# A change to a kernel

A Trainium2 kernel in raw Bass. Each change is traced through the code before it is run; then its result is given, and at the end why.

## The inputs

From the reference program:

~~~python
kernel_name = 'mk_flamingo_gated_d1_seqx_r2_c4f081'
~~~

The reference program's inputs, by name, type and shape:

~~~text
x: float32 [8, 100, 1024]
ctx_512: float32 [8, 722, 256]
g_xattn: float32 [1]
g_ffn: float32 [1]
L0_xattn_Wq: float32 [1024, 1024]
L0_xattn_Wkv_expand: float32 [2048, 256]
L0_xattn_Wout: float32 [1024, 1024]
L0_ffn_w1: float32 [4096, 1024]
L0_ffn_w2: float32 [1024, 4096]
~~~

## The kernel

This version passes the check below. Parts that the changes do not touch are left out, as marked.

~~~python
from contextlib import ExitStack
import concourse.bass as bass
from concourse import mybir
F32 = mybir.dt.float32
BF16 = mybir.dt.bfloat16
F8 = mybir.dt.float8e4
F16 = mybir.dt.float16
I16 = mybir.dt.int16
I32 = mybir.dt.int32
ALU = mybir.AluOpType
ACT = mybir.ActivationFunctionType
AX = mybir.AxisListType
P = 128
B, S, H = 8, 100, 1024
L = 256
HD = 64
F = 4096
N = B * S
HALF = N // 2
HB = B // 2
KC = H // P
LC = L // P
FC = F // P
LN_EPS = 1e-5
Q_EPS = 1e-5
Q_MAX = 127.0
NEG = -3.0e38
TINY = 1e-30
EXPONENT = 0x7F800000
TOP = 2.0 ** 14
XN_SCALE = 2.0 ** 10
NSTAGE = 4
NTILE = FC
NWI = 4
NJOB = 2 * KC
HG = 4
HSLOTS = FC + HG
NHI = 4
LAG = 3
NGROUP = 4 * KC
def flamingo_layer(nc, x_tok, x_t, ctx_t, wq, wkv, wv, wout, w1, w2, g_attn, g_ffn, out_t):
    with ExitStack() as ctx:
        def sb(name, shape, dt):
            return ctx.enter_context(nc.sbuf_tensor(name, shape, dt))
        def sem(name):
            return ctx.enter_context(nc.semaphore(name))
        def sems(names):
            return [sem(name) for name in names.split()]
        region_x = sb("region_x", [P, KC * N], F32)
        xn_T = region_x[:].bitcast(F16).rearrange("p (s c t) -> p s c t", s=2, c=KC)
# ... lines 51 to 71 left out
        xi_rows = region_h[0:S, HB * H:HB * H + H].bitcast(I16).rearrange("p (r f) -> p r f", r=2)
        xb_rows = region_h[0:S, HB * H + H:HB * H + 2 * H].bitcast(BF16).rearrange("p (r f) -> p r f", r=2)
        hq_a = region_h[:].bitcast(BF16).rearrange("p (j t) -> p j t", j=FC)
        hq = [hq_a, hq_b]
        NSM = 4
        region_q = sb("region_q", [P, KC * N // 2], F32)
        sm = region_q[0:S, 0:NSM * HALF].rearrange("p (r b k) -> p r b k", r=NSM, b=HB)
        pT = region_q[0:S, NSM * HALF:(NSM + 2) * HALF].rearrange("p (r t) -> p r t", r=2)
        xq_T = region_q[:].bitcast(BF16).rearrange("p (c t) -> p c t", c=KC)
        region_c = sb("region_c", [P, LC * N], F32)
        ctx_sb = region_c[:].rearrange("p (c t) -> p c t", c=LC)
        d_bc = region_c[:, 0:N].rearrange("p (r t) -> p r t", r=2)
        s_bc = region_c[:, N:N + HALF]
        run = region_c[:, N + HALF:N + 2 * HALF]
        stage = sb("stage", [P, NSTAGE, H], F32)
        h_more = stage[:, 1:3, :].rearrange("p r m -> p (r m)")[:, 0:HG * HALF].rearrange("p (s t) -> p s t", s=HG)
        e_bc = stage[:, 0, 0:2 * HALF].rearrange("p (r t) -> p r t", r=2)
        region_i = sb("region_i", [P, NWI * H], I16)
        wint = region_i[:].rearrange("p (r m) -> p r m", r=NWI)
        hint = region_i[:, 0:NHI * HALF].rearrange("p (r t) -> p r t", r=NHI)
        y_sb = region_i[:, NHI * HALF:(NHI + 4) * HALF].bitcast(F32).rearrange("p (r t) -> p r t", r=2)
        run4 = sb("run4", [P, HALF], F32)
        region_d = sb("region_d", [P, 2 * HALF], F32)
        diag = region_d[0:S, :].rearrange("p (r t) -> p r t", r=2)
        peaks = region_d[:, 0:2 * P].rearrange("p (r m) -> p r m", r=2)
        ident = sb("ident", [P, P], F32)
        ident_b = sb("ident_b", [P, P], BF16)
        ones = sb("ones", [P, P], F32)
        mask = sb("mask", [S, HB, S], BF16)
        bn = sb("bn", [S, B, 2, 6], F32)
        mv = sb("mv", [S, B, 2], F32)
        sums = sb("sums", [S, 2, B], F32)
        scratch = region_aw[0:S, LC * H:LC * H + H]
        tiny = sb("tiny", [S, 8, B], F32)
        minus_half = sb("minus_half", [S, HB], F32)
        smax = sb("smax", [S, 2, HB], F32)
        ssum = sb("ssum", [S, 2, HB], F32)
        srcp = sb("srcp", [S, 2, HB], F32)
        gates = sb("gates", [P, 2], F32)
        gt = sb("gt", [P, 2], F32)
        wsum = sb("wsum", [P, 2, NTILE], F32)
        wtot = sb("wtot", [P, 2, 4], F32)
        wm = sb("wm", [P, NJOB + 2], F32)
        wg = sb("wg", [P, NJOB + 2], F32)
        ws = sb("ws", [P, NJOB + 1], F32)
        wi = sb("wi", [P, NJOB + 1], F32)
        bank = [ctx.enter_context(nc.psum_tensor(f"bank{i}", [P, 512], F32)) for i in range(8)]
        x_in = [sem(f"x_in{b}") for b in range(B)]
        ctx_in, g_in = (sem(n) for n in ("ctx_in", "g_in"))
# ... lines 121 to 124 left out
        wout_in = [sem(f"wout_in{r}") for r in range(3)]
        stage_in = [sem(f"stage_in{r}") for r in range(NSTAGE)]
        consts_made, dve_own, pool_own, act_own, gate_done = sems("consts_made dve_own pool_own act_own gate_done")
        ln1_act, ln1_var, ln1_sd, ln1_ready, x_normed = sems("ln1_act ln1_var ln1_sd ln1_ready x_normed")
        x_normed_pool, tr1_done, xn_hi, xn_lo = sems("x_normed_pool tr1_done xn_hi xn_lo")
        wv_in, v_ws, peaks_made, peak_found, ws_done = sems("wv_in v_ws peaks_made peak_found ws_done")
        w_hi, w_lo = sems("w_hi w_lo")
        proj_done, qk_out, v_out, scores_done, max_done = sems("proj_done qk_out v_out scores_done max_done")
        exp_done, rcp_done, normed, p_turned, pT_out, pv_done = sems("exp_done rcp_done normed p_turned pT_out pv_done")
        attn_out, attn_lo = sems("attn_out attn_lo")
        abs_done, mag_done, sums_done, tot_done, scale_done, w_int = sems("abs_done mag_done sums_done tot_done scale_done w_int")
        w_quant, w_sign = sems("w_quant w_sign")
        o_done, x2_out, x2_turned, mean_done, xc_done = sems("o_done x2_out x2_turned mean_done xc_done")
        ln2_var, ln2_root, k_done, xi_done, xb_done = sems("ln2_var ln2_root k_done xi_done xb_done")
        xq_turned, xq_out, d_diag, d_done, d_out = sems("xq_turned xq_out d_diag d_done d_out")
        f1_done, f1_scaled, h_done, run_done, run_turned = sems("f1_done f1_scaled h_done run_done run_turned")
        se_diag, se_done, s_out, h_int, hq_done = sems("se_diag se_done s_out h_int hq_done")
        f2_done, y_scaled, y_added = sems("f2_done y_scaled y_added")
        MEAN_SLOT = 14
        SUM_W1 = (0, "S", 0)
        MAX_V = (NJOB, "M", 0)
        job_slot = {4 * (c - 2): c for c in range(2, KC)} | {9 + 2 * o: KC + o for o in range(KC)}
        slot_units = {-2: [(0, "K", 0), (0, "K", 1), (0, "M", 0), (0, "V", 0), (0, "V", 1)],
                      -1: [(0, "Q", 0), (1, "M", 0), (0, "Q", 1)]}
        for c in range(1, KC):
            s = 4 * (c - 1)
            slot_units[s] = [(c, "K", 0), (c, "K", 1)]
            slot_units[s + 1] = [(c, "Q", 0)]
            slot_units[s + 2] = [(c, "Q", 1)]
            slot_units[s + 3] = [(c, "V", 0), (c, "V", 1)]
        slot_units[MEAN_SLOT].append(SUM_W1)
        slot_units[4 * (KC - 1)] = slot_units.pop(4 * (KC - 1) - 2)
        slot_units[4 * (KC - 1) - 2] = slot_units.pop(4 * (KC - 1) - 3)
        slot_units[2] = [MAX_V] + slot_units[2]
        for s, job in job_slot.items():
            slot_units[s + 1] = [(job, "M", 0)] + slot_units.get(s + 1, [])
        part_of_q = {}
        for c in range(1, KC):
            s = 4 * (c - 1)
            part_of_q[s, (c, "Q", 0)] = range(2)
            if c < KC - 1:
                part_of_q[s + 1, (c, "Q", 0)] = range(2, KC)
                part_of_q[s + 1, (c, "Q", 1)] = range(1)
                part_of_q[s + 2, (c, "Q", 1)] = range(1, KC)
            else:
                part_of_q[s + 1, (c, "Q", 0)] = range(2, 5)
                part_of_q[s + 2, (c, "Q", 0)] = range(5, KC)
        unit_order = [u for s in sorted(slot_units) for u in slot_units[s]]
        NUMBER = {u: n for n, u in enumerate(unit_order)}
        reader = {"K": qk_out, "Q": qk_out, "V": v_out, "S": scale_done, "M": peak_found}
        COPIED = {u: sum(reader[v[1]] is reader[u[1]] for v in unit_order[:n + 1]) for n, u in enumerate(unit_order)}
        HEAD_START = {29: 0, 30: 1, 31: 2}
        def unit_copied(e, unit):
            e.wait_ge(reader[unit[1]], COPIED[unit])
        def projected(e, unit):
            e.wait_ge(proj_done, NUMBER[unit] + 1)
        ORDER = [0, 1] + [job_slot[t] for t in sorted(job_slot)]
        AT = {job: n for n, job in enumerate(ORDER)}
        def job_data(job):
            if job < KC:
                return wq_raw[:, job % 2], wq_p[:, job % 2], wq_in[job % 2], 16 * (job // 2 + 1)
            o = job - KC
            return wout_raw[:, o % 3], wout_p[:, :, o], wout_in[o % 3], 16 * (o // 3 + 1)
        NT = 4 * NTILE
        FIRST_ROUND = MEAN_SLOT + 1
        FFN_SLOT = 47
        def slot_of(n):
            p, k = divmod(n, NTILE)
            if p == 2:
                return 28 + k // 2 if k < 4 else 26 + k if k < 8 else 34 + (k - 8) * 10 // 24
            if p == 3:
                return FFN_SLOT - 2 + k // 2 if k < NSTAGE else FFN_SLOT + k - NSTAGE
            return (2 * k // 5, FIRST_ROUND + 2 * k // 5)[p]
        LOADS = (0, NTILE, 2 * NTILE - NSTAGE, 3 * NTILE - NSTAGE)
        def load_of(n):
            p, k = divmod(n, NTILE)
            return LOADS[p] + k - (NSTAGE if p % 2 else 0)
        def tile_of(k):
            return (k - NSTAGE) % NTILE
        tiles_of = {}
        for n in range(NT):
            tiles_of.setdefault(slot_of(n), []).append(n)
        LAST_SLOT = slot_of(NT - 1)
        def tiles_rounded(s):
            return [n // (2 * NTILE) * NTILE + n % NTILE for n in tiles_of.get(s, []) if n // NTILE % 2]
        def stage_tile(n):
            return stage[:, load_of(n) % NSTAGE, :]
        def stage_wait(e, n):
            e.wait_ge(stage_in[load_of(n) % NSTAGE], 16 * (load_of(n) // NSTAGE + 1))
        def abs_by_dve(t):
            return t % 2 == 1 and slot_of(t // NTILE * NTILE + t) < NGROUP
        def measured(e, t):
            e.wait_ge(mag_done if abs_by_dve(t) else abs_done, sum(abs_by_dve(v) == abs_by_dve(t) for v in range(t + 1)))
        def stage_free(e, n):
            load = load_of(n) - NSTAGE
            if load < 0:
                return
            w, i = divmod(load, 2 * NTILE - NSTAGE)
            if i < NTILE - NSTAGE:
                measured(e, w * NTILE + i)
            else:
                e.wait_ge(w_int, w * NTILE + i - (NTILE - NSTAGE) + 1)
        def by_dve(t):
            return t % 2 == 0 and not NTILE + NSTAGE <= t < NTILE + 24
        def quantised(e, t):
            e.wait_ge(w_quant if by_dve(t) else w_sign, sum(by_dve(v) == by_dve(t) for v in range(t + 1)))
        def all_quantised(e, w):
            last = NTILE * (w + 1) - 1
            quantised(e, last)
            quantised(e, max(t for t in range(last) if by_dve(t) != by_dve(last)))
        def quantised_tile(t):
            w, k = divmod(t, NTILE)
            i = tile_of(k)
            return w1_q[:, i] if w == 0 else w2_q[:, i // 4, i % 4 * KC:(i % 4 + 1) * KC]
        AT_OUTPUT_DVE = {8: [("stats", 0)], 9: [("stats", 1), ("absmax", 0)], 10: [("stats", 2), ("absmax", 1)],
                         11: [("stats", 3), ("var", 0), ("absmax", 2)], 12: [("absmax", 3), ("scales", 0)],
                         13: [("sum", 1)]}
        AT_BLOCK_PE = {1: [("x2", 4)], 5: [("x2", 5)], 9: [("x2", 6)], 14: [("x2", 7)],
                       23: [("xq", 4)], 25: [("xq", 5)], 27: [("xq", 6)], 29: [("xq", 7)], 31: [("d", 1)]}
        AT_BLOCK_DVE = {2: [("stats", 4)], 5: [("absmax", 4)], 6: [("stats", 5)], 9: [("absmax", 5)],
                        10: [("stats", 6)], 13: [("absmax", 6)], 15: [("stats", 7), ("var", 1)], 17: [("absmax", 7)],
                        18: [("scales", 1)], 19: [("cast", 4)], 21: [("cast", 5)], 23: [("cast", 6)],
                        25: [("cast", 7)]}
        AT_BLOCK_ACT = {3: [("centre", 4)], 7: [("centre", 5)], 11: [("centre", 6)], 15: [("centre", 7)],
                        18: [("round", 4)], 20: [("round", 5)], 22: [("round", 6)], 23: [("xq", 4)],
                        24: [("round", 7)], 25: [("xq", 5)], 27: [("xq", 6)], 29: [("xq", 7)], 31: [("d", 1)]}
        def h_slots(q, count=1):
            r = q % (HSLOTS + HG)
            return h_ring[:, r:r + count, :] if r < HSLOTS else h_more[:, r - HSLOTS:r - HSLOTS + count, :]
        block = ctx.enter_context(nc.Block())
        @block.sync
        def _(sp):
            def load_wq(c):
                if c >= 2:
                    sp.wait_ge(w_lo, AT[c - 2] + 1)
                sp.dma_start(wq_raw[:, c % 2], wq[c]).then_inc(wq_in[c % 2], 16)
            def load_wkv(c):
                if c >= 2:
                    projected(sp, (c - 2, "V", 1))
                sp.dma_start(wkv_sb[:, c % 2], wkv[c]).then_inc(wkv_in[c % 2], 16)
            def load_wout(o):
                if o >= 3:
                    sp.wait_ge(w_lo, AT[KC + o - 3] + 1)
                sp.dma_start(wout_raw[:, o % 3], wout[o]).then_inc(wout_in[o % 3], 16)
            def load_tile(n):
                p, k = divmod(n, NTILE)
                if p % 2 and k < NSTAGE:
                    return
                stage_free(sp, n)
                sp.dma_start(stage_tile(n), (w1, w2)[p // 2][tile_of(k) if p % 2 else k])\
                    .then_inc(stage_in[load_of(n) % NSTAGE], 16)
            for b in range(4):
                sp.dma_start(x_rows[:, b, :], x_tok[b]).then_inc(x_in[b], 16)
# ... lines 278 to 286 left out
            sp.dma_start(gates[:, 1:2], g_ffn).then_inc(g_in, 16)
            for n in range(NSTAGE):
                load_tile(n)
            load_wq(2)
            load_wq(3)
            for s in range(LAST_SLOT + 1):
                c, i = s // 4 + 2, s % 4
                if i == 2 and c < KC:
                    load_wkv(c)
                if i == 1 and 4 <= c + 1 < KC:
                    load_wq(c + 1)
                if s >= 9 and s % 2 and (s - 9) // 2 < KC:
                    load_wout((s - 9) // 2)
                if 30 <= s < 34:
                    r = s - 30
                    projected(sp, (KC - 1, "Q", 1))
                    sp.dma_start(x2_T[:, 2 * r:2 * r + 2], x_t[:, 2 * r:2 * r + 2]).then_inc(xT_in[r], 16)
                for n in tiles_of.get(s, []):
                    if n >= NSTAGE:
                        load_tile(n)
            for half in range(2):
# ... lines 308 to 315 left out
        def _(pool):
            pool.memset(ident[:], 0.0).then_inc(pool_own, 1)
            pool.memset(ident_b[:], 0.0).then_inc(pool_own, 1)
            pool.memset(mask[:], 0.0).then_inc(pool_own, 1)
            pool.memset(minus_half[:], -0.5).then_inc(pool_own, 1)
            pool.memset(ones[:], 1.0).then_inc(consts_made, 1)
            pool.wait_ge(pool_own, 4)
            for m in (ident, ident_b):
                pool.affine_select(out=m[:], in_=m[:], compare_op=ALU.not_equal, fill=1.0, base=0,
                                   pattern=[[-1, P]], channel_multiplier=1).then_inc(consts_made, 1)
            pool.affine_select(out=mask[:], in_=mask[:], compare_op=ALU.is_ge, fill=NEG, base=0,
                               pattern=[[0, HB], [-1, S]], channel_multiplier=1).then_inc(consts_made, 1)
            def round_tile(n):
                p, i = divmod(n, NTILE)
                t = p // 2 * NTILE + i
                stage_wait(pool, n)
                if i == 0:
                    pool.wait_ge(scale_done, p // 2 + 1)
                if t >= NWI:
                    quantised(pool, t - NWI)
                nc.gpsimd.tensor_scalar(wint[:, t % NWI, :], stage_tile(n), wtot[:, p // 2, 2:3], 0.0,
                                        ALU.mult, ALU.add).then_inc(w_int, 1)
            def inverse_root(half, var, done):
                hs = slice(half * HB, (half + 1) * HB)
                pool.wait_ge(var, half + 1)
                nc.gpsimd.tensor_tensor(tiny[:, 2, hs], tiny[:, 0, hs], minus_half[:], ALU.pow).then_inc(done, 1)
            def ln1_norm(half):
                pool.wait_ge(ln1_ready, half + 1)
                for b in range(half * HB + 1, (half + 1) * HB, 2):
                    nc.gpsimd.tensor_scalar(x_rows[:, b, :], x_rows[:, b, :], tiny[:, 2, b:b + 1], tiny[:, 6, b:b + 1],
                                            ALU.mult, ALU.add).then_inc(x_normed_pool, 1)
# ... lines 347 to 360 left out
        def _(act):
            def root(dst, src):
                return nc.scalar.activation(dst, src, ACT.Sqrt)
            def ln1_sums(b):
                act.wait_ge(x_in[b], 16)
                if b > 1:
                    act.wait_ge(ln1_act, b // 2)
                nc.scalar.activation(scratch, x_rows[:, b, :], ACT.Copy, accum_out=sums[:, 0, b:b + 1])\
                    .then_inc(act_own, 1)
                act.wait_ge(act_own, b // 2 * 2 + 1)
                nc.scalar.mul(tiny[:, 7, b:b + 1], sums[:, 0, b:b + 1], -1.0 / H).then_inc(act_own, 1)
                act.wait_ge(act_own, b // 2 * 2 + 2)
                nc.scalar.activation(scratch, x_rows[:, b, :], ACT.Square, bias=tiny[:, 7, b:b + 1],
                                     accum_out=sums[:, 1, b:b + 1]).then_inc(ln1_act, 1)
            def ln1_root(half):
                act.wait_ge(ln1_var, half + 1)
                root(tiny[:, 1, half * HB:(half + 1) * HB], tiny[:, 0, half * HB:(half + 1) * HB]).then_inc(ln1_sd, 1)
            def copy_xn(m):
                half, c = divmod(m, KC)
                act.wait_ge(tr1_done, m + 1)
                nc.scalar.copy(xn_T[:, 0, c, half * HALF:(half + 1) * HALF], bank[3 + m % 5][:, 0:HALF])\
                    .then_inc(xn_hi, 1)
            def split_hi(job):
                raw, pair, _, _ = job_data(job)
                act.wait_ge(ws_done, AT[job] + 1)
                if 2 <= job < KC:
                    projected(act, (job - 2, "Q", 1))
                nc.scalar.activation(pair[:, 0], raw, ACT.Copy, scale=ws[:, job:job + 1]).then_inc(w_hi, 1)
            def copy_unit(c, kind, half):
                projected(act, (c, kind, half))
                if c >= 2:
                    act.wait_ge(scores_done, 4 * (c - 1))
                src = bank[NUMBER[c, kind, half] % 3][:, 0:HALF]
                t = slice(half * HALF, (half + 1) * HALF)
                if kind == "K":
                    nc.scalar.copy(k_T[:, c % 2, t], src).then_inc(qk_out, 1)
                else:
                    nc.scalar.activation(q_T[:, c % 2, t], src, ACT.Copy, scale=wi[:, c:c + 1]).then_inc(qk_out, 1)
            def sign_tile(t):
                act.wait_ge(w_int, t + 1)
                nc.scalar.activation(quantised_tile(t), wint[:, t % NWI, :].rearrange("p (k m) -> p k m", k=KC),
                                     ACT.Sign, saturate=False).then_inc(w_sign, 1)
            def abs_tile(n):
                p, i = divmod(n, NTILE)
                stage_wait(act, n)
                if n == 2 * NTILE:
                    all_quantised(act, 0)
                t = p // 2 * NTILE + i
                before = [v for v in range(t) if not abs_by_dve(v)]
                if before:
                    measured(act, before[-1])
                nc.scalar.activation(wint[:, 0, :].bitcast(BF16), stage_tile(n), ACT.Abs, accum_out=wsum[:, p // 2, i:i + 1]).then_inc(abs_done, 1)
# ... lines 413 to 434 left out
            for s in range(NGROUP + 3):
# ... lines 436 to 458 left out
                if 4 <= s < NGROUP + 3 and s % 2 == 0:
# ... lines 460 to 463 left out
                    nc.scalar.activation(attn_T[:, 0, q // 2, (q % 2) * HALF:(q % 2 + 1) * HALF], bank[7][:, 0:HALF],
                                         ACT.Copy, scale=ws[:, NJOB:NJOB + 1]).then_inc(attn_out, 1)
                if s - 2 in job_slot:
                    split_hi(job_slot[s - 2])
# ... lines 468 to 470 left out
            def centre(n):
                act.wait_ge(mean_done, n + 1)
                if n == 0:
                    act.wait_ge(pv_done, NGROUP)
                if n == HB:
                    act.wait_ge(xi_done, HB)
                for t in range(2):
                    ins = nc.scalar.activation(xc_rows[:, n % HB, t * 512:(t + 1) * 512],
                                               bank[3 + 2 * (n % 2) + t][0:S, :], ACT.Identity,
                                               bias=tiny[:, 7, n:n + 1])
                ins.then_inc(xc_done, 1)
            def round_x(n):
                act.wait_ge(k_done, n // HB + 1)
                if n >= 2:
                    act.wait_ge(xb_done, n - 1)
                nc.scalar.activation(xi_rows[:, n % 2, :], xc_rows[:, n % HB, :], ACT.Copy,
                                     scale=tiny[:, 5, n:n + 1]).then_inc(xi_done, 1)
            def copy_xq(n):
                act.wait_ge(xq_turned, n + 1)
                src = bank[7 - n % 2][:, 0:KC * S // 2].bitcast(BF16).rearrange("p (c t) -> p c t", c=KC)
                nc.scalar.copy(xq_T[:, :, n * S:(n + 1) * S], src).then_inc(xq_out, 1)
            def copy_d(half):
                act.wait_ge(d_done, half + 1)
                nc.scalar.copy(d_bc[:, half, :], bank[3][:, 0:HALF]).then_inc(d_out, 1)
            def gelu(half, j):
                q = half * FC + j
                act.wait_ge(f1_scaled, q + 1)
                if q >= HSLOTS + HG:
                    act.wait_ge(h_int, q - HSLOTS - HG + 1)
                elif q == HSLOTS:
                    act.wait_ge(w_int, 2 * NTILE)
                elif q == 0:
                    act.wait_ge(o_done, 2 * KC)
                nc.scalar.activation(h_slots(q)[:, 0], bank[q % 3][:, 0:HALF], ACT.Gelu).then_inc(h_done, 1)
            def cast_h(q):
                act.wait_ge(h_int, q + 1)
                half, j = divmod(q, FC)
                if q == 0:
                    act.wait_ge(xq_turned, B)
                if q == FC:
                    act.wait_ge(f1_done, 2 * FC)
                nc.scalar.copy(hq[half][:, j, :], hint[:, q % NHI, :]).then_inc(hq_done, 1)
            def copy_s(half):
                act.wait_ge(se_done, half + 1)
                if half == 0:
                    act.wait_ge(w_int, 2 * NTILE)
                else:
                    act.wait_ge(h_int, FC)
                nc.scalar.copy(s_bc, bank[3][:, 0:HALF])
                nc.scalar.copy(e_bc[:, half, :], bank[4][:, 0:HALF]).then_inc(s_out, 1)
            ln2 = {"centre": centre, "round": round_x, "xq": copy_xq, "d": copy_d}
            for s in range(NGROUP + 3, FFN_SLOT - 3):
                for n in tiles_of.get(s, []):
                    abs_tile(n)
                if 39 <= s < 39 + HB:
# ... lines 526 to 531 left out
            for j in range(FC):
                gelu(0, j)
                for step, n in AT_BLOCK_ACT.get(j, []):
                    ln2[step](n)
                for t in tiles_rounded(FFN_SLOT + j - 2):
                    if not by_dve(t):
                        sign_tile(t)
            for j in range(FC):
# ... lines 540 to 542 left out
                if j == LAG:
                    copy_s(0)
            for j in range(FC - LAG - 2, FC):
                cast_h(j)
            copy_s(1)
            for j in range(FC):
                cast_h(FC + j)
        @block.vector
        def _(dve):
            count = [0]
            def link(ins):
                count[0] += 1
                ins.then_inc(dve_own, 1)
                dve.wait_ge(dve_own, count[0])
            def inv_root(hs):
                ve, r, t = (tiny[:, i, hs] for i in (0, 2, 3))
                link(nc.vector.tensor_tensor(t, r, r, ALU.mult))
                link(nc.vector.tensor_tensor(t, t, ve, ALU.mult))
                link(nc.vector.tensor_scalar(t, t, -0.5, 1.5, ALU.mult, ALU.add))
                link(nc.vector.tensor_tensor(r, r, t, ALU.mult))
            def largest(job):
                raw, _, arrived, value = job_data(job)
                dve.wait_ge(arrived, value)
                link(nc.vector.tensor_reduce(wm[:, job:job + 1], raw, AX.X, ALU.max, apply_absolute_value=True))
                nc.vector.tensor_scalar(peaks[:, 0, :], ident[:], wm[:, job:job + 1], None, ALU.mult)\
                    .then_inc(peaks_made, 1)
            def find_peak(unit, first, count):
                projected(dve, unit)
                src = bank[NUMBER[unit] % 3][:, 0:count * P].rearrange("p (r m) -> p r m", r=count)
                nc.vector.tensor_reduce(wg[:, first:first + count], src, AX.X, ALU.max).then_inc(peak_found, 1)
                unit_copied(dve, unit)
            def power_below(v):
                link(nc.vector.tensor_scalar(v, v, TINY, None, ALU.max))
                link(nc.vector.tensor_scalar(v.bitcast(I32), v.bitcast(I32), EXPONENT, None, ALU.bitwise_and))
            def scale(job):
                find_peak((job, "M", 0), job, 1)
                g = wg[:, job:job + 1]
                power_below(g)
                link(nc.vector.reciprocal(ws[:, job:job + 1], g))
                if job < KC:
                    nc.vector.tensor_scalar(wi[:, job:job + 1], g, HD ** -0.5 / (TOP * XN_SCALE), None, ALU.mult)
                else:
                    if job == KC:
                        dve.wait_ge(gate_done, 1)
                    link(nc.vector.tensor_scalar(wi[:, job:job + 1], g, 1.0 / TOP, wi[:, NJOB:NJOB + 1],
                                                 ALU.mult, ALU.mult))
                    nc.vector.tensor_tensor(wi[:, job:job + 1], wi[:, job:job + 1], gt[:, 0:1], ALU.mult)
                nc.vector.tensor_scalar(ws[:, job:job + 1], ws[:, job:job + 1], TOP, None, ALU.mult).then_inc(ws_done, 1)
            def split_lo(job):
                raw, pair, _, _ = job_data(job)
                dve.wait_ge(w_hi, AT[job] + 1)
                nc.vector.scalar_tensor_tensor(pair[:, 1], raw, ws[:, job:job + 1], pair[:, 0],
                                               ALU.mult, ALU.subtract).then_inc(w_lo, 1)
            def v_magnitudes():
                dve.wait_ge(ctx_in, 16)
                dve.wait_ge(wv_in, 16)
                nc.vector.tensor_reduce(wm[:, NJOB:NJOB + 1], region_c[:], AX.X, ALU.max, apply_absolute_value=True)
                link(nc.vector.tensor_reduce(wm[:, NJOB + 1:NJOB + 2], wv_all, AX.X, ALU.max,
                                             apply_absolute_value=True))
                for r in range(2):
                    last = nc.vector.tensor_scalar(peaks[:, r, :], ident[:], wm[:, NJOB + r:NJOB + r + 1], None,
                                                   ALU.mult)
                last.then_inc(peaks_made, 1)
            def attn_scale():
                find_peak(MAX_V, NJOB, 2)
                g = wg[:, NJOB:NJOB + 1]
                link(nc.vector.scalar_tensor_tensor(g, g, float(L), wg[:, NJOB + 1:NJOB + 2], ALU.mult, ALU.mult))
                power_below(g)
                link(nc.vector.reciprocal(ws[:, NJOB:NJOB + 1], g))
                nc.vector.tensor_scalar(wi[:, NJOB:NJOB + 1], g, 1.0 / TOP, None, ALU.mult)
                nc.vector.tensor_scalar(ws[:, NJOB:NJOB + 1], ws[:, NJOB:NJOB + 1], TOP, None, ALU.mult)\
                    .then_inc(v_ws, 1)
            def ln1_stats(b):
                dve.wait_ge(x_in[b], 16)
                for t in range(2):
                    last = nc.vector.bn_stats(bn[:, b, t, :], x_rows[:, b, t * 512:(t + 1) * 512])
                link(last)
                link(nc.vector.bn_aggr(mv[:, b, :], bn[:, b, :, :]))
            def ln1_norm(half):
                hs = slice(half * HB, (half + 1) * HB)
                even, odd = (slice(half * HB + i, (half + 1) * HB, 2) for i in range(2))
                nc.vector.tensor_scalar(tiny[:, 7, even], mv[:, even, 0], -1.0, None, ALU.mult)
                nc.vector.tensor_scalar(tiny[:, 0, even], mv[:, even, 1], LN_EPS, None, ALU.add)
                dve.wait_ge(ln1_act, HB // 2 * (half + 1))
                nc.vector.tensor_scalar(tiny[:, 0, odd], sums[:, 1, odd], 1.0 / H, LN_EPS, ALU.mult, ALU.add)\
# ... lines 628 to 630 left out
                inv_root(hs)
                link(nc.vector.tensor_scalar(tiny[:, 2, hs], tiny[:, 2, hs], XN_SCALE, None, ALU.mult))
                nc.vector.tensor_tensor(tiny[:, 6, hs], tiny[:, 7, hs], tiny[:, 2, hs], ALU.mult).then_inc(ln1_ready, 1)
                for b in range(half * HB, (half + 1) * HB, 2):
                    nc.vector.tensor_scalar(x_rows[:, b, :], x_rows[:, b, :], tiny[:, 7, b:b + 1], tiny[:, 2, b:b + 1],
                                            ALU.add, ALU.mult).then_inc(x_normed, 1)
            def xn_low(m):
                half, c = divmod(m, KC)
                t = slice(half * HALF, (half + 1) * HALF)
                dve.wait_ge(xn_hi, m + 1)
                nc.vector.tensor_tensor(xn_T[:, 1, c, t], bank[3 + m % 5][:, 0:HALF], xn_T[:, 0, c, t], ALU.subtract)\
                    .then_inc(xn_lo, 1)
            def copy_v(c, half):
                u = NUMBER[c, "V", half]
                projected(dve, (c, "V", half))
                if c >= 2:
                    dve.wait_ge(pv_done, 4 * (c - 1))
                nc.vector.tensor_copy(v_rows[:, c % 2, half * HB:(half + 1) * HB, :],
                                      bank[u % 3][0:S, :].rearrange("p (b f) -> p b f", b=HB)).then_inc(v_out, 1)
            def clip_tile(t):
                dve.wait_ge(w_int, t + 1)
                nc.vector.tensor_scalar(quantised_tile(t), wint[:, t % NWI, :].rearrange("p (k m) -> p k m", k=KC),
                                        1.0, -1.0, ALU.min, ALU.max, saturate=False).then_inc(w_quant, 1)
            def sum_tile(n):
                p, i = divmod(n, NTILE)
                stage_wait(dve, n)
                nc.vector.tensor_reduce(wsum[:, p // 2, i:i + 1], stage_tile(n), AX.X, ALU.add,
                                        apply_absolute_value=True).then_inc(mag_done, 1)
            def sum_columns(w):
                tiles = range(NTILE * w, NTILE * (w + 1))
                measured(dve, max(t for t in tiles if abs_by_dve(t)))
                measured(dve, max(t for t in tiles if not abs_by_dve(t)))
                nc.vector.tensor_reduce(wtot[:, w, 0:1], wsum[:, w, :], AX.X, ALU.add).then_inc(sums_done, 1)
            def finish_scale(w):
                if w == 0:
                    projected(dve, SUM_W1)
                else:
                    dve.wait_ge(tot_done, 1)
                src = bank[NUMBER[SUM_W1] % 3 if w == 0 else 5]
                link(nc.vector.tensor_scalar(wtot[:, w, 1:2], src[:, 0:1], 1.0 / (F * H), Q_EPS,
                                             ALU.mult, ALU.max))
                link(nc.vector.reciprocal(wtot[:, w, 2:3], wtot[:, w, 1:2]))
                nc.vector.tensor_scalar(wtot[:, w, 3:4], wtot[:, w, 1:2], 1.0 / Q_MAX, None, ALU.mult)\
                    .then_inc(scale_done, 1)
            ln1_stats(0)
# ... lines 676 to 679 left out
            ln1_stats(4)
            scale(0)
            for m in range(3):
                xn_low(m)
# ... lines 684 to 691 left out
            for m in range(KC, 2 * KC):
                xn_low(m)
            scale(1)
            split_lo(1)
            def attn_low(q):
                dve.wait_ge(attn_out, q + 1)
                c, t = q // 2, slice(q % 2 * HALF, (q % 2 + 1) * HALF)
                nc.vector.scalar_tensor_tensor(attn_T[:, 1, c, t], bank[7][:, 0:HALF], ws[:, NJOB:NJOB + 1],
                                               attn_T[:, 0, c, t], ALU.mult, ALU.subtract).then_inc(attn_lo, 1)
            def invert_sums(g):
                dve.wait_ge(exp_done, g + 1)
                if g >= 2:
                    dve.wait_ge(normed, g - 1)
                nc.vector.reciprocal(srcp[:, g % 2, :], ssum[:, g % 2, :]).then_inc(rcp_done, 1)
            for s in range(NGROUP):
                if s:
                    invert_sums(s - 1)
                dve.wait_ge(scores_done, s + 1)
                link(nc.vector.tensor_reduce(smax[:, s % 2, :],
                                             bank[3 + s % 2][0:S, 0:HALF].rearrange("p (b k) -> p b k", b=HB),
                                             AX.X, ALU.max))
                nc.vector.tensor_scalar(smax[:, s % 2, :], smax[:, s % 2, :], -1.0, None, ALU.mult)\
                    .then_inc(max_done, 1)
                for t in tiles_rounded(s - 1):
                    if by_dve(t):
                        clip_tile(t)
                if s >= 5 and s % 2 == 1:
                    attn_low((s - 5) // 2)
                if s == MEAN_SLOT + 1:
                    finish_scale(0)
                for c, kind, half in slot_units.get(s, []):
                    if kind == "V":
                        copy_v(c, half)
                if s == 2:
                    attn_scale()
                if s - 1 in job_slot:
                    scale(job_slot[s - 1])
                if s in job_slot:
                    largest(job_slot[s])
                if s == 1:
                    v_magnitudes()
                if s - 3 in job_slot:
                    split_lo(job_slot[s - 3])
                for n in tiles_of.get(s, []):
                    if n // NTILE % 2 == 0 and abs_by_dve(n // (2 * NTILE) * NTILE + n % NTILE):
                        sum_tile(n)
                if s == MEAN_SLOT - 1:
                    sum_columns(0)
            invert_sums(NGROUP - 1)
            def gated_add(u):
                half, o = divmod(u, KC)
                dve.wait_ge(o_done, u + 1)
                if u < KC and u % 2 == 0:
                    dve.wait_ge(xT_in[u // 2], 16)
                x2 = x2_T[:, o, half * HALF:(half + 1) * HALF]
                nc.vector.scalar_tensor_tensor(x2, bank[u % 3][:, 0:HALF], wi[:, KC + o:KC + o + 1], x2,
                                               ALU.mult, ALU.add)\
                    .then_inc(x2_out, 1)
            def ln2_stats(n):
                dve.wait_ge(x2_turned, n + 1)
                for t in range(2):
                    last = nc.vector.bn_stats(bn[:, n, t, :], bank[3 + 2 * (n % 2) + t][0:S, :])
                link(last)
                link(nc.vector.bn_aggr(mv[:, n, :], bn[:, n, :, :]))
                nc.vector.tensor_scalar(tiny[:, 7, n:n + 1], mv[:, n, 0:1], -1.0, None, ALU.mult).then_inc(mean_done, 1)
            def ln2_absmax(n):
                dve.wait_ge(xc_done, n + 1)
                link(nc.vector.tensor_reduce(tiny[:, 4, n:n + 1], xc_rows[:, n % HB, :], AX.X, ALU.max,
                                             apply_absolute_value=True))
            def ln2_var_step(half):
                hs = slice(half * HB, (half + 1) * HB)
                nc.vector.tensor_scalar(tiny[:, 0, hs], mv[:, hs, 1], LN_EPS, None, ALU.add).then_inc(ln2_var, 1)
            def ln2_scales(half):
                hs = slice(half * HB, (half + 1) * HB)
# ... lines 766 to 768 left out
                link(nc.vector.tensor_tensor(am, am, r, ALU.mult))
                link(nc.vector.tensor_scalar(am, am, Q_EPS, None, ALU.max))
                link(nc.vector.reciprocal(t, am))
                nc.vector.scalar_tensor_tensor(k, t, Q_MAX, r, ALU.mult, ALU.mult).then_inc(k_done, 1)
                link(nc.vector.tensor_scalar(d, am, wtot[0:S, 0, 3:4], None, ALU.mult))
                if half:
                    dve.wait_ge(d_done, 1)
                spread(0, d).then_inc(d_diag, 1)
            def spread(r, v):
                return nc.vector.tensor_tensor(diag[:, r, :].rearrange("p (b k) -> p b k", b=HB),
                                               ident[0:S, 0:S].unsqueeze(1).to_broadcast([S, HB, S]),
                                               v.to_broadcast([S, HB, S]), ALU.mult)
            def cast_x(n):
                dve.wait_ge(xi_done, n + 1)
                if n >= 2:
                    dve.wait_ge(xq_turned, n - 1)
                nc.vector.tensor_copy(xb_rows[:, n % 2, :], xi_rows[:, n % 2, :]).then_inc(xb_done, 1)
# ... lines 786 to 788 left out
            for u in range(2 * KC):
# ... lines 790 to 799 left out
                gated_add(u)
                for step, n in AT_OUTPUT_DVE.get(u, []):
                    ln2[step](n)
            def scale_block(q):
                dve.wait_ge(f1_done, q + 1)
                if q % FC == 0:
                    dve.wait_ge(d_out, q // FC + 1)
                nc.vector.tensor_tensor(bank[q % 3][:, 0:HALF], bank[q % 3][:, 0:HALF], d_bc[:, q // FC, :], ALU.mult)\
                    .then_inc(f1_scaled, 1)
            def run_max(g):
                dve.wait_ge(h_done, HG * (g + 1))
                h = h_slots(HG * g, HG).rearrange("p j t -> p t j")
                if g % (FC // HG) == 0:
                    if g:
                        dve.wait_ge(run_turned, 1)
                    nc.vector.tensor_reduce(run, h, AX.X, ALU.max, apply_absolute_value=True).then_inc(run_done, 1)
                else:
                    link(nc.vector.tensor_reduce(run4[:], h, AX.X, ALU.max, apply_absolute_value=True))
                    dve.wait_ge(run_done, g)
                    nc.vector.tensor_tensor(run, run, run4[:], ALU.max).then_inc(run_done, 1)
            def round_h(q):
                if q % FC == 0:
                    dve.wait_ge(s_out, q // FC + 1)
                if q == 0:
                    all_quantised(dve, 1)
                if q >= NHI:
                    dve.wait_ge(hq_done, q - NHI + 1)
                nc.vector.tensor_tensor(hint[:, q % NHI, :], h_slots(q)[:, 0], s_bc, ALU.mult).then_inc(h_int, 1)
            def h_scales(half):
                dve.wait_ge(run_turned, half + 1)
                am, s, e = (tiny[:, i, 0:HB] for i in (4, 5, 6))
                link(nc.vector.tensor_reduce(am, bank[3][0:S, :].rearrange("p (b f) -> p b f", b=HB), AX.X, ALU.max))
                link(nc.vector.tensor_scalar(am, am, Q_EPS, None, ALU.max))
                link(nc.vector.reciprocal(s, am))
                link(nc.vector.tensor_scalar(s, s, Q_MAX, None, ALU.mult))
                link(nc.vector.tensor_scalar(e, am, wtot[0:S, 1, 3:4], gt[0:S, 1:2], ALU.mult, ALU.mult))
                dve.wait_ge(d_done, 2)
# ... lines 837 to 840 left out
            for q in range(2 * FC):
                scale_block(q)
                if q >= FC + LAG:
                    round_h(q - FC - LAG)
                if q % HG == 0 and q:
                    run_max(q // HG - 1)
                for step, n in AT_BLOCK_DVE.get(q, []):
                    ln2[step](n)
                for t in tiles_rounded(FFN_SLOT + q - 2):
# ... lines 850 to 857 left out
            for u in range(2 * KC):
                if u < KC:
                    for j in range(4 * u - 4, 4 * u) if u < KC - 1 else range(4 * u - 4, FC):
                        if j >= 0:
                            round_h(FC + j)
# ... lines 863 to 871 left out
                nc.vector.tensor_tensor(y, y, x2_T[:, o, half * HALF:(half + 1) * HALF], ALU.add).then_inc(y_added, 1)
        @block.tensor
        def _(pe):
            def turn_x(half):
                pe.wait_ge(consts_made, 4)
                pe.wait_ge(x_normed, HB // 2 * (half + 1))
                pe.wait_ge(x_normed_pool, HB // 2 * (half + 1))
                for c in range(KC):
                    m = half * KC + c
                    if m >= 5:
                        pe.wait_ge(xn_lo, m - 4)
                    for b in range(HB):
                        last = nc.tensor.transpose(bank[3 + m % 5][:, b * S:(b + 1) * S],
                                                   x_rows[:, half * HB + b, c * P:(c + 1) * P], ident[0:S, 0:S])
                    last.then_inc(tr1_done, 1)
            def split_product(out, w, x, ks, first, final):
                for k in ks:
                    wk = [w[:, p, k * P:(k + 1) * P] for p in range(2)]
                    xk = [x[:, p, k] for p in range(2)]
                    for n, (a, b) in enumerate(((0, 0), (0, 1), (1, 0))):
                        last = nc.tensor.matmul(out, wk[a], xk[b], start=(k == first and n == 0),
                                                stop=(k == final and n == 2))
                return last
            def project(c, kind, half, ks=range(KC)):
                u = NUMBER[c, kind, half]
                if u >= 3 and 0 in ks:
                    unit_copied(pe, unit_order[u - 3])
                w = wkv_sb[:, c % 2]
                t = slice(half * HALF, (half + 1) * HALF)
                if kind in "KV":
                    pe.wait_ge(wkv_in[c % 2], 16 * (c // 2 + 1))
                    if c == 0:
                        pe.wait_ge(ctx_in, 16)
                if kind == "S":
                    last = total(0)
                elif kind == "M":
                    pe.wait_ge(peaks_made, COPIED[c, kind, half])
                    count = 2 if c == NJOB else 1
                    last = nc.tensor.matmul(bank[u % 3][:, 0:count * P], ones[:], region_d[:, 0:count * P],
                                            start=True, stop=True)
                elif kind == "K":
                    for k in range(LC):
                        last = nc.tensor.matmul(bank[u % 3][:, 0:HALF], w[:, k, :], ctx_sb[:, k, t],
                                                start=(k == 0), stop=(k == LC - 1))
                elif kind == "V":
                    for b in range(HB):
                        n = half * HB + b
                        for k in range(LC):
                            last = nc.tensor.matmul(bank[u % 3][0:S, b * P:(b + 1) * P],
                                                    ctx_sb[:, k, n * S:(n + 1) * S], w[:, LC + k, :],
                                                    start=(k == 0), stop=(k == LC - 1))
                else:
                    pe.wait_ge(w_lo, AT[c] + 1)
                    if c == 0:
                        pe.wait_ge(xn_lo, KC * (half + 1))
                    last = split_product(bank[u % 3][:, 0:HALF], wq_p[:, c % 2], xn_T[:, :, :, t], ks, 0, KC - 1)
                if KC - 1 in ks:
                    last.then_inc(proj_done, 1)
            def scores(q):
                c, half = divmod(q, 2)
                unit_copied(pe, (c, "Q", half))
                unit_copied(pe, (c, "K", half))
                if q == 0:
                    pe.wait_ge(xn_lo, 2 * KC)
                else:
                    pe.wait_ge(exp_done, 2 * q)
                for h in range(2):
                    nc.tensor.matmul(bank[3 + h][0:S, 0:HALF], ident_b[0:S, 0:S],
                                     mask[:].rearrange("p b k -> p (b k)"), start=True, stop=False)
                for b in range(HB):
                    t = slice((half * HB + b) * S, (half * HB + b + 1) * S)
                    for h in range(2):
                        rows = slice(HD * h, HD * (h + 1))
                        last = nc.tensor.matmul(bank[3 + h][0:S, b * S:(b + 1) * S], q_T[rows, c % 2, t],
                                                k_T[rows, c % 2, t], start=False, stop=(b == HB - 1))
                        if b == HB - 1:
                            last.then_inc(scores_done, 1)
            def turn_p(g):
                pe.wait_ge(normed, g + 1)
                if g >= 2:
                    pe.wait_ge(pT_out, g - 1)
                for b in range(HB):
                    last = nc.tensor.transpose(bank[5 + g % 2][0:S, b * S:(b + 1) * S], sm[:, g % NSM, b, :],
                                               ident[0:S, 0:S])
                last.then_inc(p_turned, 1)
            def weigh_v(q):
                c, half = divmod(q, 2)
                pe.wait_ge(pT_out, 2 * q + 2)
                unit_copied(pe, (c, "V", half))
                if q:
                    pe.wait_ge(attn_lo, q)
                for b in range(HB):
                    for h in range(2):
                        last = nc.tensor.matmul(bank[7][HD * h:HD * (h + 1), b * S:(b + 1) * S],
                                                v_rows[:, c % 2, half * HB + b, HD * h:HD * (h + 1)],
                                                pT[:, h, b * S:(b + 1) * S], start=True, stop=True)
                last.then_inc(pv_done, 2)
            def total(w):
                pe.wait_ge(sums_done, w + 1)
                out = bank[NUMBER[SUM_W1] % 3 if w == 0 else 5]
                return nc.tensor.matmul(out[:, 0:1], ones[:], wtot[:, w, 0:1], start=True, stop=True)
            def out_proj(u, ks=range(KC)):
                half, o = divmod(u, KC)
                if 0 in ks:
                    pe.wait_ge(w_lo, NJOB)
                    if u < 3:
                        pe.wait_ge(v_out, 2 * KC)
                        pe.wait_ge(qk_out, 4 * KC)
                    else:
                        pe.wait_ge(x2_out, u - 2)
                pe.wait_ge(attn_lo, 2 * ks[-1] + 1 + half)
# ... lines 983 to 986 left out
            def turn_x2(n):
                pe.wait_ge(x2_out, KC * (n // HB + 1))
                if n < 2:
                    pe.wait_ge((exp_done, pT_out)[n], NGROUP)
                else:
                    pe.wait_ge(xc_done, n - 1)
                if n == HB:
# ... lines 994 to 996 left out
                for c in range(KC):
                    last = nc.tensor.transpose(bank[3 + 2 * (n % 2) + c // 4][0:S, c % 4 * P:(c % 4 + 1) * P],
                                               x2_T[:, c, n * S:(n + 1) * S], ident[:])
                last.then_inc(x2_turned, 1)
            def turn_xq(n):
                pe.wait_ge(xb_done, n + 1)
                if n == 0:
                    pe.wait_ge(attn_lo, 2 * KC)
                if n >= 2:
                    pe.wait_ge(xq_out, n - 1)
                out = bank[7 - n % 2][:, 0:KC * S // 2].bitcast(BF16)
                for c in range(KC):
                    last = nc.tensor.transpose(out[:, c * S:(c + 1) * S], xb_rows[:, n % 2, c * P:(c + 1) * P],
                                               ident_b[0:S, 0:S])
                last.then_inc(xq_turned, 1)
            def spread_d(half):
                pe.wait_ge(d_diag, half + 1)
                pe.wait_ge(xc_done, HB * (half + 1) - 1)
                nc.tensor.matmul(bank[3][:, 0:HALF], ones[0:S, :], diag[:, 0, :], start=True, stop=True)\
                    .then_inc(d_done, 1)
# ... lines 1017 to 1031 left out
            def turn_run(half):
                pe.wait_ge(run_done, FC // HG * (half + 1))
                pe.wait_ge((d_out, s_out)[half], 2 - half)
                for b in range(HB):
                    last = nc.tensor.transpose(bank[3][0:S, b * P:(b + 1) * P], run[:, b * S:(b + 1) * S], ident[:])
                last.then_inc(run_turned, 1)
            def spread_se(half):
                pe.wait_ge(se_diag, 2 * half + 2)
                nc.tensor.matmul(bank[3][:, 0:HALF], ones[0:S, :], diag[:, 0, :], start=True, stop=True)
                nc.tensor.matmul(bank[4][:, 0:HALF], ones[0:S, :], diag[:, 1, :], start=True, stop=True)\
                    .then_inc(se_done, 1)
# ... lines 1043 to 1111 left out
def kernel(x, ctx_512, g_xattn, g_ffn, L0_xattn_Wq, L0_xattn_Wkv_expand, L0_xattn_Wout, L0_ffn_w1, L0_ffn_w2):
# ... lines 1113 to 1115 left out
    def a(v):
        return np.asarray(v)
    x, ctxs = a(x), a(ctx_512)
    def tiles(w):
        o, i = w.shape
        return w.reshape(o // P, P, i // P, P).transpose(0, 3, 2, 1)
# ... lines 1122 to 1139 left out
    aps = [nc.dram_tensor(k, v.shape, mybir.dt.from_np(v.dtype), kind="ExternalInput").ap() for k, v in arrays.items()]
    out = nc.dram_tensor("out_t", (KC, P, N), F32, kind="ExternalOutput").ap()
# ... lines 1142 to 1146 left out
~~~

## The check

Each version is built for the chip and then run in the instruction-level simulator with its race detector on. The run must end, and the outputs must be finite and agree with the reference within bounds. A version can fail by a data race, a semaphore race, a deadlock, NaN or inf, wrong values, a read of memory that it has not written, or a refusal by the build. The simulator fills memory that was never written with NaN and refuses most reads of bytes that still belong to an earlier tile.

## Change 1, to the kernel above

~~~diff
--- before.py
+++ after.py
@@ -157,7 +157,7 @@
         slot_units[4 * (KC - 1) - 2] = slot_units.pop(4 * (KC - 1) - 3)
         slot_units[2] = [MAX_V] + slot_units[2]
         for s, job in job_slot.items():
-            slot_units[s + 1] = [(job, "M", 0)] + slot_units.get(s + 1, [])
+            slot_units[s + 1] = slot_units.get(s + 1, []) + [(job, "M", 0)]
         part_of_q = {}
         for c in range(1, KC):
             s = 4 * (c - 1)
@@ -225,7 +225,7 @@
             else:
                 e.wait_ge(w_int, w * NTILE + i - (NTILE - NSTAGE) + 1)
         def by_dve(t):
-            return t % 2 == 0 and not NTILE + NSTAGE <= t < NTILE + 24
+            return t % (3 if t < NTILE else 2) == 0 and not NTILE + NSTAGE <= t < NTILE + 24
         def quantised(e, t):
             e.wait_ge(w_quant if by_dve(t) else w_sign, sum(by_dve(v) == by_dve(t) for v in range(t + 1)))
         def all_quantised(e, w):
@@ -724,8 +724,8 @@
                         copy_v(c, half)
                 if s == 2:
                     attn_scale()
-                if s - 1 in job_slot:
-                    scale(job_slot[s - 1])
+                if s - 2 in job_slot:
+                    scale(job_slot[s - 2])
                 if s in job_slot:
                     largest(job_slot[s])
                 if s == 1:
~~~

### Trace

1. The diff, in order.
   - Hunk 1 moves `(job, "M", 0)` from the front to the end of slot `s + 1`. It touches `unit_order`, `NUMBER`, `COPIED`, and the unit banks 0 to 2.
   - Hunk 2 makes `by_dve(t)` use `t % 3` for t below 32. It touches the `w_quant`/`w_sign` shares, `wint` and `w1_q`.
   - Hunk 3 runs `scale(job)` at `s - 2 in job_slot`, one slot later. It touches `peak_found`, `wg`, `ws`, `wi`, `ws_done`, and the order against `largest` and `v_magnitudes`, which write `peaks`.

2. Numbers for hunk 1. `job_slot` is {0:2, 4:3, 8:4, 12:5, 16:6, 20:7} plus {9:8, 11:9, 13:10, ..., 23:15}.
   - Slot -2 holds units 0 to 4, with (0,M)=2. Slot -1 holds 5 to 7, with (1,M)=6. Slot 0 holds (1,K,0)=8 and (1,K,1)=9.
   - Slot 1 is now (1,Q,0)=10, (2,M)=11. Slot 2 is MAX_V=12, (1,Q,1)=13.
   - Both sides use the same tables, so the numbering agrees. Among M units the order is still (0), (1), (2), MAX_V, so `COPIED` is 1, 2, 3, 4.

3. Bank reuse: MAX_V, unit 12, goes to bank 0 after unit 9 is copied, counted in `qk_out`. Unit 14 waits on unit 11, which needs `peak_found` at 3. Do the DVE's increments come in that order? Step 6 follows this.

4. Hunk 2. `quantised`, `all_quantised`, `clip_tile` and `sign_tile` all derive from the same predicate. For w=0, tile 31 has 31 % 3 = 1, so ACT owns it; the last DVE tile is 30, and `max(t for t in range(last) if by_dve(t) != by_dve(last))` finds it. Tile 3 moves to the DVE and tiles 2 and 4 to ACT. ACT's Sign of an int16 tile and the DVE's clip to ±1 give the same ternary value for integers. The visible ACT call tests `not by_dve(t)`; the loop body inside the slot range is left out. Nothing wrong appears here.

5. Hunk 3, the `peaks` buffer. `largest(job)` writes `peaks[:, 0, :]`, and the M matmul reads `region_d[:, 0:count * P]`. Formerly `scale(2)` ran in DVE slot 1 before `v_magnitudes()`; its `projected(dve, unit)` proved that the M matmul had read `peaks`. What orders that now?
   - DVE slot 0: `largest(2)` writes `peaks`, and `peaks_made` reaches 3.
   - DVE slot 1: it waits `exp_done` 1 and `scores_done` 2. Each `scores(q)` gives two increments, so `scores(0)` meets the latter. There is no V unit. `scale` now needs `s - 2 in job_slot`, which is false for -1.
   - `v_magnitudes()` then waits only `ctx_in`, `wv_in` and, through `link`, the DVE's own `dve_own` before writing both rows of `peaks`.
   - PE reads for (2,M), unit 11, after `peaks_made` 3, behind the rest of (1,Q,0).

   None of the visible waits covers `proj_done` 12. The PE body is left out, but the DVE waits printed here concern only the first score group. The matmul may read either job 2's diagonal or MAX_V's, and the write is unordered with it. The Trainium skill's overview says engines run in parallel and synchronize only through semaphores. This is a real unordered pair.

6. The question of step 3. In DVE slot 2, `attn_scale()` runs before `scale(job_slot[0])`. Visible peak counts by then are 2, from `scale(0)` and `scale(1)`. `find_peak(MAX_V, NJOB, 2)` increments `peak_found` to 3, then `unit_copied(dve, unit)` waits for `COPIED[MAX_V]` = 4. The fourth increment would come from `scale(2)`, later on the same DVE queue. The DVE stops there for ever, provided slot 2 is reached.

7. The same overwrite recurs. In slot 9 the DVE runs `largest(8)` while (4,M) has its read in PE slot 9 and `scale(4)` waits until DVE slot 10. Slots 12/13, 16/17 and 20/21 have the same shape. The later users are otherwise consistent: `split_hi` waits `ws_done`, and `split_lo` at `s - 3` waits `w_hi`. In slot s+2 ACT waits for the DVE's `scale` of that slot.

8. Weighing. Two faults stand: the unordered rewrite of `peaks` by `v_magnitudes()` in slot 1 against the matmul of (2,M), and the self-wait on `peak_found` in slot 2. Neither depends on chance: the missing order holds on every schedule, as does the hang. The rewrite comes earlier in the DVE's program, so a simulator with its race detector on should report it before the DVE stalls. The forecast is a data race on `region_d`, with a deadlock as the close second if the detector does not stop the run first.

Verdict before the run: it fails with a data race (chance of passing: 2 in 100).

### Result

The version failed with a data race.

~~~text
RaceCondition: Single-core race (core 0)
WRITE(region_d) without proper synchronization with prior op READ(region_d) which is PE instruction #173, but this WRITE is only synchronized with PE instructions through #144.
Prior Instruction I-3447 :  PE Matmult wait:S[peaks_made]>=3 out=[dt.float32@bank2_set:[[512, 128], [1, 128]]] in=[dt.float32@region_d_set:[[800, 128], [1, 128]], dt.float32@ones_set:[[128, 128], [1, 128]]] start_tensor_calc=True stop_tensor_calc=True tile_size=(128, 128) tile_position=(0, 0)  update:S[proj_done]++1
Current Instruction I-1952 : DVE TensorScalarPtr wait:S[dve_own]>=32 out=[dt.float32@region_d_set:[[800, 128], [1, 128]]] in=[dt.float32@ident_set:[[128, 128], [1, 128]], dt.float32@wm_set+16:[[18, 128], [1, 1]]] op0=AluOpType.mult reverse0=False op1=AluOpType.bypass reverse1=False apply_transpose=False is_tensor_scalar_addr=False is_scalar_tensor_tensor=False is_tensor_tensor_scan=False negate_second_output=False 
~~~

## Trying a fix

Step 5 found it. I-3447, PE #173, waiting `peaks_made` 3, is (2,M) in bank 2; I-1952, reading `wm` at 16, is `v_magnitudes()`, synchronized only through #144. Restoring the `scale` slot supplies `proj_done` 12, and likewise removes the faults of steps 6 and 7.

~~~diff
--- before.py
+++ after.py
@@ -725,6 +725,6 @@
                 if s == 2:
                     attn_scale()
-                if s - 2 in job_slot:
-                    scale(job_slot[s - 2])
+                if s - 1 in job_slot:
+                    scale(job_slot[s - 1])
                 if s in job_slot:
                     largest(job_slot[s])
~~~

In every slot `scale` again waits for its M product before `largest` or `v_magnitudes()` rewrites `peaks`, and `peak_found` reaches 3 before `attn_scale()`. The moved M units and the new `by_dve` shares stay. The risk is a cycle: the DVE now waits for an M unit behind the Q or K units of its slot, and unit 13 waits for unit 10. Their printed waits are met earlier or by ACT; the left-out bodies keep some doubt. Chance of passing: 80 in 100.

The patched version passed the check.

The run confirms that `scale` one slot after `largest`, without the deferral, is free of the race and the hang in the simulator; the patched version was not run on a chip. It cures the fault by restoring the wait that ordered the writes to `peaks`. It gives up hunk 3, so no `largest` may run ahead of the previous `scale`. Hunks 1 and 2 passed together and were not tested alone.

## Why change 1 failed

The deciding rule is from the Trainium skill's architecture page: engines are ordered only by semaphores, and unsynchronized access to shared memory is a real hazard. Before the change, `projected(dve, unit)` inside `find_peak` gave that order, ahead of every rewrite of `peaks`. A chip could therefore feed MAX_V's diagonal into job 2's peak; not run there.

The trace in hindsight. The forecast was right. Step 5 decided it, with the very pair in the message.

Step 7's list of overlaps holds but is short: slots 11/12, 15/16 and 19/20 have the same shape. The patched version covers them all, since `scale(job_slot[s - 1])` again stands before `largest(job_slot[s])`.

Step 6's hang follows from the printed code but was not run: `peak_found` stands at 2, MAX_V makes it 3, and `COPIED` asks 4 before `scale(2)`. The patched version lacks it, since `scale(2)` runs in slot 1, before `attn_scale()` in slot 2.

Steps 4 and 5 noted left-out ACT and PE loop bodies; the race rests on printed DVE waits and is confirmed by the message.

To carry over. When a consumer step is moved a slot later, list the waits inside it and find each buffer rewrite that relied on them, here `projected` before the next write of `peaks`. Then check that cumulative semaphore counts still match the queue order of the increments.
